# Priming of the scatter semaphore in the Pool program of the attention phase

A Trainium2 kernel in raw Bass, reviewed for correctness before it was run.

## The reference

~~~python
import numpy as np
import jax
import jax.numpy as jnp
def _softmax(x, axis=-1):
    return jax.nn.softmax(x, axis=axis)
def _gelu(x):
    return jax.nn.gelu(x, approximate=True)
def _silu(x):
    return jax.nn.silu(x)
def _sigmoid(x):
    return jax.nn.sigmoid(x)
def _layernorm(x, axis=-1, eps=1e-05):
    m = jnp.mean(x, axis=axis, keepdims=True)
    v = jnp.var(x, axis=axis, keepdims=True)
    return (x - m) / jnp.sqrt(v + eps)
def _scatter_add(tgt, idx, src, axis=0):
    return tgt.at[idx].add(src)
def _segment_sum(src, seg, n):
    return jax.ops.segment_sum(src, seg, n)
kernel_name = 'mk_lm_tower_d1_tok_ids2048_r4_aa84c8'
def setup_inputs(seed: int=0):
    np.random.seed(seed)
    _w = jnp.asarray
    def _rec_inputs():
        import jax
        import jax.numpy as jnp
        _rk = jax.random.key(seed)
        x = jax.random.randint(jax.random.fold_in(_rk, 1), (8, 1024), 0, 12564, jnp.int32)
        return x
    x = _rec_inputs()
    def _L0_tok_setup():
        import jax, jax.numpy as jnp
        import numpy as np
        import math
        VOCAB = 50257
        EMBED_DIM = 512
        N_FREQ = 64
        B, T = (8, 512)
        key = jax.random.key(seed)
        ks = jax.random.split(key, 7)
        token_ids = jax.random.randint(ks[0], (B, T), 0, VOCAB)
        init_freqs = jnp.linspace(0.01, 1.0, N_FREQ)[None, :] * jnp.ones((VOCAB, 1))
        frequencies = init_freqs + jax.random.normal(ks[1], (VOCAB, N_FREQ)) * 0.01
        phases = jax.random.normal(ks[2], (VOCAB, N_FREQ)) * 0.1
        amplitudes = jnp.ones((VOCAB, N_FREQ), dtype=jnp.float32)
        lim = 1.0 / math.sqrt(2 * N_FREQ)
        W_proj = jax.random.uniform(ks[3], (EMBED_DIM, 2 * N_FREQ), minval=-lim, maxval=lim)
        b_proj = jax.random.uniform(ks[4], (EMBED_DIM,), minval=-lim, maxval=lim)
        token_bias = jnp.zeros((VOCAB, EMBED_DIM), dtype=jnp.float32)
        return {'token_ids': token_ids, 'frequencies': frequencies, 'phases': phases, 'amplitudes': amplitudes, 'W_proj': W_proj, 'b_proj': b_proj, 'token_bias': token_bias}
    _L0_tok_all = _L0_tok_setup()
    _L0_tok_in = {k: v for k, v in _L0_tok_all.items() if k in ('frequencies', 'phases', 'amplitudes', 'W_proj', 'b_proj', 'token_bias')}
    del _L0_tok_all
    def _L0_attn_setup():
        import jax, jax.numpy as jnp
        import numpy as np
        D_MODEL = 512
        NUM_HEADS = 16
        HEAD_DIM = D_MODEL // NUM_HEADS
        SCALE = HEAD_DIM ** (-0.5)
        ALPHA = 1.0
        key = jax.random.key(seed)
        ks = jax.random.split(key, 9)
        B, T = (2, 512)
        s = 0.02
        w = lambda k: jax.random.normal(k, (D_MODEL, D_MODEL), jnp.float32) * s
        b = lambda k: jax.random.normal(k, (D_MODEL,), jnp.float32) * s
        return {'x': jax.random.normal(ks[0], (B, T, D_MODEL), jnp.float32), 'q_w': w(ks[1]), 'q_b': b(ks[2]), 'k_w': w(ks[3]), 'k_b': b(ks[4]), 'v_w': w(ks[5]), 'v_b': b(ks[6]), 'o_w': w(ks[7]), 'o_b': b(ks[8])}
    _L0_attn_all = _L0_attn_setup()
    _L0_attn_in = {k: v for k, v in _L0_attn_all.items() if k in ('q_w', 'q_b', 'k_w', 'k_b', 'v_w', 'v_b', 'o_w', 'o_b')}
    del _L0_attn_all
    def _L0_ffn_setup():
        import jax, jax.numpy as jnp
        import numpy as np
        E = 32
        K = 6
        H = 512
        I = 256
        T = 512
        CAP = 192
        SCALE = 1.5
        SWIGLU_LIMIT = 10.0
        key = jax.random.key(seed)
        ks = jax.random.split(key, 9)
        def s(k, shape, fan):
            return jax.random.normal(k, shape, jnp.float32) * fan ** (-0.5)
        return {'x': jax.random.normal(ks[0], (1, T, H), jnp.float32), 'gate_w': s(ks[1], (E, H), H), 'bias': jax.random.normal(ks[2], (E,), jnp.float32) * 0.01, 'w_gate': s(ks[3], (E, I, H), H), 'w_up': s(ks[4], (E, I, H), H), 'w_down': s(ks[5], (E, H, I), I), 'sg': s(ks[6], (I, H), H), 'su': s(ks[7], (I, H), H), 'sd': s(ks[8], (H, I), I)}
    _L0_ffn_all = _L0_ffn_setup()
    _L0_ffn_in = {k: v for k, v in _L0_ffn_all.items() if k in ('gate_w', 'bias', 'w_gate', 'w_up', 'w_down', 'sg', 'su', 'sd')}
    del _L0_ffn_all
    return {'x': x, 'L0_tok_frequencies': _L0_tok_in['frequencies'], 'L0_tok_phases': _L0_tok_in['phases'], 'L0_tok_amplitudes': _L0_tok_in['amplitudes'], 'L0_tok_W_proj': _L0_tok_in['W_proj'], 'L0_tok_b_proj': _L0_tok_in['b_proj'], 'L0_tok_token_bias': _L0_tok_in['token_bias'], 'L0_attn_q_w': _L0_attn_in['q_w'], 'L0_attn_q_b': _L0_attn_in['q_b'], 'L0_attn_k_w': _L0_attn_in['k_w'], 'L0_attn_k_b': _L0_attn_in['k_b'], 'L0_attn_v_w': _L0_attn_in['v_w'], 'L0_attn_v_b': _L0_attn_in['v_b'], 'L0_attn_o_w': _L0_attn_in['o_w'], 'L0_attn_o_b': _L0_attn_in['o_b'], 'L0_ffn_gate_w': _L0_ffn_in['gate_w'], 'L0_ffn_bias': _L0_ffn_in['bias'], 'L0_ffn_w_gate': _L0_ffn_in['w_gate'], 'L0_ffn_w_up': _L0_ffn_in['w_up'], 'L0_ffn_w_down': _L0_ffn_in['w_down'], 'L0_ffn_sg': _L0_ffn_in['sg'], 'L0_ffn_su': _L0_ffn_in['su'], 'L0_ffn_sd': _L0_ffn_in['sd']}
def reference(x, L0_tok_frequencies, L0_tok_phases, L0_tok_amplitudes, L0_tok_W_proj, L0_tok_b_proj, L0_tok_token_bias, L0_attn_q_w, L0_attn_q_b, L0_attn_k_w, L0_attn_k_b, L0_attn_v_w, L0_attn_v_b, L0_attn_o_w, L0_attn_o_b, L0_ffn_gate_w, L0_ffn_bias, L0_ffn_w_gate, L0_ffn_w_up, L0_ffn_w_down, L0_ffn_sg, L0_ffn_su, L0_ffn_sd):
    import jax
    import jax.numpy as jnp
    def _L0_tok_ref(token_ids, frequencies, phases, amplitudes, W_proj, b_proj, token_bias):
        import jax, jax.numpy as jnp
        import numpy as np
        import math
        VOCAB = 50257
        EMBED_DIM = 512
        N_FREQ = 64
        B, T = (8, 512)
        freq = frequencies[token_ids]
        phase = phases[token_ids]
        amp = amplitudes[token_ids]
        Tlen = token_ids.shape[1]
        t = jnp.arange(Tlen, dtype=jnp.float32)
        theta = 2.0 * jnp.pi * freq * t[None, :, None] + phase
        sin_c = amp * jnp.sin(theta)
        cos_c = amp * jnp.cos(theta)
        wave_repr = jnp.concatenate([sin_c, cos_c], axis=-1)
        embedded = jnp.einsum('btf,df->btd', wave_repr, W_proj) + b_proj
        return embedded + token_bias[token_ids]
    def _L0_attn_ref(x, q_w, q_b, k_w, k_b, v_w, v_b, o_w, o_b):
        import jax, jax.numpy as jnp
        import numpy as np
        D_MODEL = 512
        NUM_HEADS = 16
        HEAD_DIM = D_MODEL // NUM_HEADS
        SCALE = HEAD_DIM ** (-0.5)
        ALPHA = 1.0
        B, T, D = x.shape
        H, HD = (NUM_HEADS, HEAD_DIM)
        def proj_split(w, bias):
            y = x @ w.T + bias
            return y.reshape(B, T, H, HD).transpose(0, 2, 1, 3).reshape(B * H, T, HD)
        Q = proj_split(q_w, q_b)
        K = proj_split(k_w, k_b)
        V = proj_split(v_w, v_b)
        S = jnp.einsum('hid,hjd->hij', K, Q) * SCALE
        idx = jnp.arange(T)
        delta = idx[:, None] - idx[None, :]
        decay = jnp.where(delta < 0, 0.0, -delta.astype(jnp.float32) ** ALPHA)
        S = jnp.where(delta < 0, -jnp.inf, S) + decay
        C = jax.nn.softmax(S, axis=-1)
        attn = jnp.einsum('hij,hjd->hid', C, V)
        attn = attn.reshape(B, H, T, HD).transpose(0, 2, 1, 3).reshape(B, T, D)
        return attn @ o_w.T + o_b
    def _L0_ffn_ref(x, gate_w, bias, w_gate, w_up, w_down, sg, su, sd):
        import jax, jax.numpy as jnp
        import numpy as np
        E = 32
        K = 6
        H = 512
        I = 256
        T = 512
        CAP = 192
        SCALE = 1.5
        SWIGLU_LIMIT = 10.0
        B, S, Hd = x.shape
        h = x.reshape(-1, Hd)
        logits = h @ gate_w.T
        scores = jnp.sqrt(jax.nn.softplus(logits))
        _, topk_idx = jax.lax.top_k(scores + bias[None, :], K)
        topk_w = jnp.take_along_axis(scores, topk_idx, axis=1)
        topk_w = topk_w / jnp.sum(topk_w, axis=-1, keepdims=True)
        topk_w = topk_w * SCALE
        eid = topk_idx.reshape(-1)
        onehot = jax.nn.one_hot(eid, E, dtype=jnp.int32)
        pos = jnp.cumsum(onehot, axis=0) - 1
        pos = jnp.take_along_axis(pos, eid[:, None], axis=1)[:, 0]
        valid = pos < CAP
        pos = jnp.where(valid, pos, CAP)
        h_rep = jnp.repeat(h, K, axis=0)
        xb = jnp.zeros((E, CAP + 1, Hd), x.dtype).at[eid, pos].set(h_rep)
        g = jnp.einsum('ech,eih->eci', xb, w_gate)
        u = jnp.einsum('ech,eih->eci', xb, w_up)
        inter = jax.nn.silu(g) * u
        yb = jnp.einsum('eci,ehi->ech', inter, w_down)
        w_slot = jnp.where(valid, topk_w.reshape(-1), 0.0)
        y = yb[eid, pos] * w_slot[:, None]
        routed = y.reshape(-1, K, Hd).sum(axis=1)
        si = jax.nn.silu(h @ sg.T) * (h @ su.T)
        si = jnp.clip(si, -SWIGLU_LIMIT, SWIGLU_LIMIT)
        shared = si @ sd.T
        return (routed + shared).reshape(B, S, Hd)
    h = _L0_tok_ref(x, L0_tok_frequencies, L0_tok_phases, L0_tok_amplitudes, L0_tok_W_proj, L0_tok_b_proj, L0_tok_token_bias)
    h = h + _L0_attn_ref(_layernorm(h, axis=-1), L0_attn_q_w, L0_attn_q_b, L0_attn_k_w, L0_attn_k_b, L0_attn_v_w, L0_attn_v_b, L0_attn_o_w, L0_attn_o_b)
    h = h + _L0_ffn_ref(_layernorm(h, axis=-1), L0_ffn_gate_w, L0_ffn_bias, L0_ffn_w_gate, L0_ffn_w_up, L0_ffn_w_down, L0_ffn_sg, L0_ffn_su, L0_ffn_sd)
    return h
_drawn_inputs = setup_inputs
def setup_inputs(seed=0):
    import zlib
    import numpy as np
    out = dict(_drawn_inputs(seed))
    spreads = {'L0_tok_amplitudes': (1.0, 0.2), 'L0_tok_token_bias': (0.0, 0.1)}
    factors = {'L0_attn_q_b': 64.0, 'L0_attn_k_b': 14.194}
    for name, (base, spread) in spreads.items():
        noise = np.random.default_rng([zlib.crc32(name.encode()), seed]).standard_normal(out[name].shape)
        drawn = base * np.exp(spread * noise) if base else spread * noise
        out[name] = jnp.asarray(drawn.astype(out[name].dtype))
    for name, factor in factors.items():
        out[name] = (out[name] * factor).astype(out[name].dtype)
    return out
~~~

## The kernel before

This version failed with a semaphore race:

~~~text
SemaphoreRace: Pool (I-1563) waits for semaphore $131 a_consts_made >= 1, which can be met by Pool (I-1560) (incremented it to 1) and also by Activation (I-4261) (incremented it to 3): on hardware the wait may pass after either.
~~~

Parts that the change does not touch are left out, as marked.

~~~python
from contextlib import ExitStack
from dataclasses import dataclass
import concourse.bass as bass
from concourse import mybir
F32 = mybir.dt.float32
BF16 = mybir.dt.bfloat16
I32 = mybir.dt.int32
U32 = mybir.dt.uint32
ALU = mybir.AluOpType
ACT = mybir.ActivationFunctionType
AXX = mybir.AxisListType.X
EXP_LN_TABLES = "natural_log_exp_and_others"
P = 128
NB, T = 8, 1024
D = 512
DC = D // P
NF = 64
H, HD = 16, 32
G = H * HD // P
HG = H // G
NT = T // P
E, TOPK, INNER, CAP = 32, 6, 256, 192
MC = INNER // P
HALF = T // 2
SCALE = HD ** -0.5
ROUTED_SCALE = 1.5
LIMIT = 10.0
EPS = 1e-5
NROW = NF * 3 + D
XROW = D + 1 + E
TOKENS = NB * T
SLOT_T = CAP // 2
NEG = -1e30
# ... lines 34 to 37 left out
def wait_apart(eng, sem, value, passed):
    wait_from_1(eng, sem, value)
    eng.sem_inc(passed, 1)
class Chain:
    def __init__(self, eng, sem, before):
# ... lines 43 to 50 left out
TWO_PI = 6.283185307179586
ROUND = 12582912.0
# ... lines 53 to 55 left out
PI_BELOW = 3.1415925
def embed(nc, io, dram):
    with ExitStack() as ctx:
        def sb(name, shape, dt=F32):
            return ctx.enter_context(nc.sbuf_tensor("e_" + name, shape, dt))
        def sem(name):
            return ctx.enter_context(nc.semaphore("e_" + name))
# ... lines 63 to 90 left out
        ps_wave = [ctx.enter_context(nc.psum_tensor(f"e_ps_wave{p}", [P, 512], F32)) for p in range(2)]
        ps_hid = [ctx.enter_context(nc.psum_tensor(f"e_ps_hid{p}", [P, 512], F32)) for p in range(2)]
        ps_tr = [ctx.enter_context(nc.psum_tensor(f"e_ps_tr{p}", [P, 512], F32)) for p in range(2)]
# ... lines 94 to 117 left out
        DVE_STEPS = 8 + 2 * NT + 1
        N_CONSTS = 9
        TWO = 2
        block = ctx.enter_context(nc.Block())
        @block.sync
        def _(sp):
            for p in range(2):
                sp.sem_inc(hidden_out[p], 16)
                sp.sem_inc(normed_out[p], 16)
            for dst, src in ((w_proj, io["w_projT"]), (ident, io["c_ident"]), (b_proj, io["b_proj"]),
                             (b_out, io["o_b"]), (position, io["c_position"]), (index_all, io["xT"]),
# ... lines 129 to 149 left out
        @block.gpsimd
        def _(pool):
            nc.gpsimd.memset(half_pi[:], TWO_PI / 4)
            nc.gpsimd.memset(eps[:], EPS)
            nc.gpsimd.memset(one_row[:], 1.0)
            nc.gpsimd.memset(empty_slots[:], 0.0).then_inc(slots_set, 1)
            pool.wait_ge(consts_in, 16 * N_CONSTS)
            pool.wait_ge(slots_set, 1)
            nc.gpsimd.tensor_copy(empty_slots[:, :, D], spare[:]).then_inc(slots_set, 1)
            def gather(pair, p):
                b = pair * 2 + p
                pool.wait_ge(rows_free[p], pair + 1)
                nc.gpsimd.tensor_copy(index[:, p, :], index_all[:, bass.ds(b * NT, NT)]).then_inc(index_done, 1)
                wait_apart(pool, index_done, b + 1, passed)
                for t in range(NT):
                    nc.gpsimd.indirect_dma_start(
                        rows[p][:, t, :], None, io["table"],
                        bass.IndirectOffsetOnAxis(ap=index[:, p, t:t + 1], axis=0)).then_inc(rows_in[p], 16)
            def add_output_bias(pair, p):
                b = pair * 2 + p
                for t in range(NT):
                    pool.wait_ge(normed_done, NT * b + t + 1)
                    nc.gpsimd.tensor_tensor(hidden[p][:, t, :], hidden[p][:, t, :], b_out[:],
                                            ALU.add).then_inc(residual_done, 1)
            for p in range(2):
                gather(0, p)
            pool.wait_ge(b_out_done, 1)
            with pool.Fori(0, NB // 2 - 1) as pair:
                for p in range(2):
                    gather(pair + 1, p)
# ... lines 180 to 183 left out
        def _(dve):
            for p in range(2):
                dve.sem_inc(rows_free[p], 1)
            dve.sem_inc(hidden_done, TWO)
            dve.wait_ge(consts_in, 16 * N_CONSTS)
            nc.vector.tensor_copy(v_b_all[:], v_b[:].unsqueeze(2).broadcast_to((P, G, P))).then_inc(v_b_spread, 1)
            dve.wait_ge(v_b_turned, 1)
            nc.vector.tensor_tensor(b_out[:], ps_tr[0][:], b_out[:], ALU.add).then_inc(b_out_done, 1)
            with dve.Fori(0, NB // 2) as pair:
                for p in range(2):
# ... lines 194 to 229 left out
                    nc.vector.tensor_copy(deviation[:], moments[:, :, 1]).then_inc(variance_done, 1)
                    dve.sem_inc(rows_free[p], 1)
                    dve.wait_ge(deviation_done, b + 1)
                    chain.done(nc.vector.reciprocal(deviation[:], deviation[:]))
# ... lines 234 to 240 left out
        def _(act):
            act.sem_inc(waves_t_done, 1)
            act.sem_inc(normed_t_done, TWO)
            with act.Fori(0, NB // 2) as pair:
                for p in range(2):
# ... lines 246 to 265 left out
        def _(pe):
            pe.sem_inc(tr_ps_full, 4)
            pe.sem_inc(wave_ps_full, TWO)
            pe.sem_inc(hid_ps_full, 1)
            pe.wait_ge(consts_in, 16 * N_CONSTS)
            pe.wait_ge(slots_set, 1)
# ... lines 272 to 298 left out
GROUPS = [(half, j) for half in range(2) for j in range(NT * (half + 1) // 2)]
N_GROUPS = len(GROUPS)
HALF_GROUPS = NT // 2
ROW_TILES = [(i, 0) for i in range(NT)] + [(i, 1) for i in range(NT // 2, NT)]
ITEMS = HG * N_GROUPS
RING = 6
N_PROBS = 2 * HG
ADDS = HG * (N_GROUPS - 2)
EARLY_ADDS = HG * (HALF_GROUPS - 1)
SOFT_LEAST = 2.0 ** -62
PIECES = HALF // P
QUARTERS = 4
FINAL = G * NB
SHIFT = 5
PROJECTIONS = [("q", 0), ("k", 0), ("q", 1), ("k", 1), ("v", 0), ("v", 1)]
N_PROJ = len(PROJECTIONS)
A, B, C = range(3)
PROJECT_AT = {0: ((2, A), (3, A), (3, C), (4, C), (7, C), (9, C)),
# ... lines 317 to 319 left out
OUT_AT = ((0, A), (0, C), (1, C), (2, C), (6, A), (7, A), (8, A), (9, A))
QUARTER_AT = ((("turn", 0), 4, A), (("turn", 1), 4, B), (("route", 0), 5, C), (("up", 0), 6, C), (("up", 1), 8, C),
              (("place", 0), 10, C), (("down", 0), 11, A), (("down", 1), 11, C))
LATE_SUMS_AT, LATE_MAXIMA_AT, EARLY_SUMS_AT, EARLY_MAXIMA_AT = (1, A), (1, B), (5, A), (5, B)
LATE_DIVIDE, EARLY_DIVIDE = (1, 2, 3, 4), (6, 8, 9, 10)
N_PROLOGUE = 2 * N_PROJ + 1
# ... lines 326 to 375 left out
FIRST_BATCH = batch(0, N_PROLOGUE, first=True)
AFTER_FIRST = N_PROLOGUE + uses_of(FIRST_BATCH)
PER_BATCH = uses_of(batch(1, AFTER_FIRST, t=0))
LAST_BATCH = batch(NB - 1, AFTER_FIRST + PER_BATCH * (NB - 2), t=NB - 2, last=True)
AFTER_LAST = AFTER_FIRST + PER_BATCH * (NB - 2) + uses_of(LAST_BATCH)
N_QUARTER = len(QUARTER_AT)
EPILOGUE_SUMS = AFTER_LAST
EPILOGUE_OUT = EPILOGUE_SUMS + 1
EPILOGUE_QUARTERS = EPILOGUE_OUT + NT
# ... lines 385 to 391 left out
            step(st)
    for st in LAST_BATCH:
        step(st)
def attend(nc, io, dram):
    with ExitStack() as ctx:
        def sb(name, shape, dt=F32):
            return ctx.enter_context(nc.sbuf_tensor("a_" + name, shape, dt))
        def ps(name):
            return ctx.enter_context(nc.psum_tensor("a_" + name, [P, 512], F32))
        def sem(name):
            return ctx.enter_context(nc.semaphore("a_" + name))
        q_w, k_w, v_w, o_w = (sb(n, [P, DC, D]) for n in ("q_w", "k_w", "v_w", "o_w"))
        sg, su = (sb(n, [P, DC, INNER]) for n in ("sg", "su"))
        sd = sb("sd", [P, MC, D])
        router_w = sb("router_w", [P, DC, E])
        q_b, k_b = sb("q_b", [P, G]), sb("k_b", [P, G])
        router_b = sb("router_b", [P, E])
        ident, ident_b = sb("ident", [P, P]), sb("ident_b", [P, P], BF16)
        ones_b = sb("ones_b", [P, P], BF16)
        ones = sb("ones", [P, HD])
        before_b, mask_b = sb("before_b", [P, P], BF16), sb("mask_b", [P, P], BF16)
        experts_row = sb("experts_row", [P, E])
        token = sb("token", [P, 2])
        decay = sb("decay", [P, T])
        key_shift = sb("key_shift", [P, T], BF16)
        q_t, k_t = ([sb(f"{n}_t{g}", [P, T]) for g in range(G)] for n in "qk")
        values = [sb(f"values{g}", [P, NT, P]) for g in range(G)]
        normed_t = sb("normed_t", [P, DC, T])
        first_probs = [[sb(f"first_probs{half}{h}", [P, HALF]) for h in range(HG)] for half in range(2)]
        probs = [sb(f"probs{k}", [P, HALF]) for k in range(N_PROBS)]
        attn_t = sb("attn_t", [P, G, T])
        sum_inv = [sb(f"sum_inv{half}", [P, HALF]) for half in range(2)]
        row_max = sb("row_max", [P, NT, HG, 2])
        unused = sb("unused", [P, HG, HALF], BF16)
        max_cols = sb("max_cols", [P, NT, P], BF16)
        row_shift = [sb(f"row_shift{p}", [P, T], BF16) for p in range(2)]
        residual = [sb(f"residual{j}", [P, D]) for j in range(2)]
        hidden = [sb(f"hidden{j}", [P, D]) for j in range(2)]
        rows = [sb(f"rows{p}", [P, 2, XROW]) for p in range(2)]
        rows_t = sb("rows_t", [P, DC, 2 * P])
        stats, moments = sb("stats", [P, 2, 6]), sb("moments", [P, 2, 2])
        rstd, variance, square = sb("rstd", [P, 2]), sb("variance", [P, 2]), sb("square", [P, 2])
        gate_e, gate_up = sb("gate_e", [P, 2 * P]), sb("gate_up", [P, 4 * P])
        inner_t = sb("inner_t", [P, MC, 2 * P])
        minus_abs, plus, soft_w, soft_ln, soft, score, chosen = (
            sb(n, [P, 2, E]) for n in ("minus_abs", "plus", "soft_w", "soft_ln", "soft", "score", "chosen"))
        soft_e, ranked = minus_abs, soft
        top, top_at, top_f = sb("top", [P, 2, 8]), sb("top_at", [P, 2, 8], U32), sb("top_f", [P, 2, 8])
        is_top = sb("is_top", [P, 2, TOPK, E], BF16)
        at_top = gate_up[:, 0:2 * TOPK * E].rearrange("p (j k e) -> p j k e", j=2, k=TOPK)
        place, over = sb("place", [P, 2, TOPK]), sb("over", [P, 2, TOPK])
        place_i = [sb(f"place_i{p}", [P, 2, TOPK], I32) for p in range(2)]
        total, total_inv = sb("total", [P, 2]), sb("total_inv", [P, 2])
        chosen_b, counts_b = sb("chosen_b", [P, 2, E], BF16), sb("counts_b", [P, 2, E], BF16)
        counts = sb("counts", [P, E])
        ps_ring = [ps(f"ps_ring{k}") for k in range(RING)]
        ps_heads = ps("ps_heads")
        ps_dense = ps("ps_dense")
        consts_in, consts_made, normed_in = sem("consts_in"), sem("consts_made"), sem("normed_in")
        dense_full, dense_free = sem("dense_full"), sem("dense_free")
        rows_full, rows_done, max_done = sem("rows_full"), sem("rows_done"), sem("max_done")
        scores_full, exp_done, attended, added = (sem(n) for n in ("scores_full", "exp_done", "attended", "added"))
        heads_taken, sums_inverted, heads_done = sem("heads_taken"), sem("sums_inverted"), sem("heads_done")
        residual_in, residual_out = ([sem(f"{n}{j}") for j in range(2)] for n in ("residual_in", "residual_out"))
        hidden_in, out_stored = ([sem(f"{n}{j}") for j in range(2)] for n in ("hidden_in", "out_stored"))
        tail_step = sem("tail_step")
        var_done, rstd_log, rstd_guessed, normed_done = (
            sem(n) for n in ("var_done", "rstd_log", "rstd_guessed", "normed_done"))
        gate_e_done, inner_done = sem("gate_e_done"), sem("inner_done")
        minus_abs_done, soft_e_done, soft_ln_done, soft_done, root_log, root_guessed = (
            sem(n) for n in ("minus_abs_done", "soft_e_done", "soft_ln_done", "soft_done", "root_log", "root_guessed"))
        counted, placed, scattered, rows_free = (sem(n) for n in ("counted", "placed", "scattered", "rows_free"))
        passed = sem("passed")
        consts = [(q_w, "q_w"), (k_w, "k_w"), (v_w, "v_w"), (o_w, "o_w"), (sg, "sg"), (su, "su"), (sd, "sd"),
                  (router_w, "router_w"), (q_b, "q_b"), (k_b, "k_b"), (router_b, "router_b"),
                  (ident, "c_ident"), (experts_row, "c_experts"), (token, "c_token"), (decay, "c_decay")]
        before_f = probs[0][:, 0:P]
        key_shift_f = attn_t[:, 0, :]
        max_cols_f = attn_t[:, 1, :].rearrange("p (i m) -> p i m", i=NT)
        N_CONSTS = len(consts) + 3
        N_MADE = 3
        FREE = 16
        SCATTERS = 16 * 2 * TOPK
        TAIL_STEPS = 49
        def shape(m):
            half, j = GROUPS[m]
            i0 = max(half * HALF, j * P)
            return half, j, i0, (half + 1) * HALF - i0
        def row_shape(k):
            i, c = ROW_TILES[k]
            return i, c, c * HALF, min((i + 1) * P, (c + 1) * HALF) - c * HALF
        def score_bank(m, h):
            return ps_ring[(2 * HG * m + h) % RING]
        def row_bank(k, h):
            return ps_ring[(2 * HG * k + HG + h) % RING]
        def probs_of(m, h):
            half, j = GROUPS[m]
            if j == 0:
                return first_probs[half][h]
            return probs[(HG * later(m) + h) % N_PROBS]
        def later(m):
            return m - 1 if m < HALF_GROUPS else m - 2
        def group_of_later(k):
            return k + 1 if k < HALF_GROUPS - 1 else k + 2
        def half_tiles(half):
            return slice(half * NT // 2, (half + 1) * NT // 2)
        def half_cols(half):
            return slice(half * HALF, (half + 1) * HALF)
        block = ctx.enter_context(nc.Block())
        @block.sync
        def _(sp):
            out_rows = io["out"][0:TOKENS, :].rearrange("(b t) d -> b t d", b=NB)
            for j in range(2):
                sp.sem_inc(out_stored[j], FREE)
            for dst, name in consts:
                sp.dma_start(dst[:], io[name]).then_inc(consts_in, 16)
            sp.dma_start(before_f, io["c_before"]).then_inc(consts_in, 16)
            sp.dma_start(key_shift_f, io["c_key_shift"]).then_inc(consts_in, 16)
            sp.dma_start(max_cols_f, io["c_max_cols"]).then_inc(consts_in, 16)
            def load_normed(b):
                sp.dma_start(normed_t[:], dram["normed_t"][b]).then_inc(normed_in, 16)
            def tile_rows(i):
                return slice(i * P, (i + 1) * P)
            def load_residual(t, i):
                j = i % 2
                wait_from_1(sp, residual_out[j], 16 * (NT // 2 * t + i // 2))
                sp.dma_start(residual[j][:], dram["hidden"][t, tile_rows(i), :]).then_inc(residual_in[j], 16)
            def store_residual(t, i, n):
                sp.wait_ge(dense_free, n + 1)
                sp.dma_start(dram["hidden"][t, tile_rows(i), :], residual[i % 2][:]).then_inc(residual_out[i % 2], 16)
            def load_hidden(t, q, j):
                sp.wait_ge(out_stored[j], FREE + 16 * (QUARTERS * t + q))
                sp.wait_ge(residual_out[j], 16 * (NT // 2 * t + q + 1))
                sp.dma_start(hidden[j][:], dram["hidden"][t, tile_rows(2 * q + j), :]).then_inc(hidden_in[j], 16)
            def store_out(t, q, j, n):
                sp.wait_ge(dense_free, n + 1)
                sp.dma_start(out_rows[t, tile_rows(2 * q + j), :], hidden[j][:]).then_inc(out_stored[j], 16)
            def store_residuals(t, number):
                for i in range(NT):
                    store_residual(t, i, number(i))
                    if i + 2 < NT:
                        load_residual(t, i + 2)
                    if i < 2:
                        load_hidden(t, 0, i)
            def step(st):
                if st.t is not None and st.g == 0:
                    store_residuals(st.t, lambda i: st.number("out", i))
                if st.g == 1 and st.projects and not (isinstance(st.b, int) and st.b == NB - 1):
                    sp.wait_ge(dense_full, st.number("v", 1) + 1)
                    load_normed(st.b + 1)
                if st.t is not None:
                    for j in range(2):
                        store_out(st.t, st.g, j, st.number("down", j))
                    if st.g + 1 < QUARTERS:
                        for j in range(2):
                            load_hidden(st.t, st.g + 1, j)
                if st.g == G - 1:
                    for i in range(2):
                        load_residual(st.b, i)
            load_normed(0)
            for_batches(sp, step)
            store_residuals(NB - 1, lambda i: EPILOGUE_OUT + i)
            for q in range(QUARTERS):
                for j in range(2):
                    store_out(NB - 1, q, j, epilogue_use(q, "down", j))
                if q + 1 < QUARTERS:
                    for j in range(2):
                        load_hidden(NB - 1, q + 1, j)
            for j in range(2):
                sp.wait_ge(out_stored[j], FREE + 16 * QUARTERS * NB)
                sp.wait_ge(residual_out[j], 16 * NT // 2 * NB)
            sp.wait_ge(scattered, FREE + SCATTERS * (QUARTERS * NB + 1))
        @block.gpsimd
        def _(pool):
            slot_rows = dram["slots"].rearrange("e c x -> (e c) x")
            pool.sem_inc(scattered, FREE)
            pool.sem_inc(placed, 1)
            nc.gpsimd.memset(ones_b[:], 1.0)
            nc.gpsimd.memset(ones[:], 1.0)
            nc.gpsimd.memset(rows[1][:], 0.0)
            nc.gpsimd.memset(place_i[1][:], E * CAP)
            nc.gpsimd.memset(row_max[:], NEG)
            nc.gpsimd.memset(counts[:], 0.0).then_inc(consts_made, 1)
            pool.wait_ge(consts_made, 1)
            def add_probs(st, m):
                half, j, i0, width = shape(m)
                if j == 0:
                    return
                if j == 1:
                    pool.wait_ge(attended, N_GROUPS * st.s + m)
                at = slice(HALF - width, HALF)
                for h in range(HG):
                    pool.wait_ge(exp_done, ITEMS * st.s + HG * m + h + 1)
                    wait_from_1(pool, added, ADDS * st.s + HG * (later(m) - 1) + h + 1)
                    total_of = first_probs[half][h][:, at]
                    nc.gpsimd.tensor_tensor(total_of, total_of, probs_of(m, h)[:, 0:width], ALU.add).then_inc(added, 1)
            def scatter_one(p, k):
                j, choice = k // TOPK, k % TOPK
                nc.gpsimd.indirect_dma_start(
                    slot_rows, bass.IndirectOffsetOnAxis(ap=place_i[p][:, j, choice:choice + 1], axis=0), rows[p][:, j, :],
                    None, bounds_check=E * CAP - 1, oob_is_err=False).then_inc(scattered, 16)
            def scatter_through(count):
                pool.wait_ge(scattered, FREE + SCATTERS * count)
            def step(st):
                for m in range(N_GROUPS):
                    add_probs(st, m)
                    if st.t is None:
                        continue
                    x = QUARTERS * st.t + st.g
                    if m == 1:
                        scatter_through(x)
                        pool.sem_inc(rows_free, 1)
                        wait_apart(pool, placed, x + 1, passed)
                    for k in range(2 * TOPK):
                        if m == 1 + k * (N_GROUPS - 1) // (2 * TOPK):
                            scatter_one((st.g + 1) % 2, k)
            for_batches(pool, step)
            for q in range(QUARTERS + 1):
                x = QUARTERS * (NB - 1) + q
                scatter_through(x)
                pool.sem_inc(rows_free, 1)
                wait_apart(pool, placed, x + 1, passed)
                for k in range(2 * TOPK):
                    scatter_one((q + 1) % 2, k)
        @block.scalar
        def _(act):
            act.preload_act_table_set(EXP_LN_TABLES)
            act.wait_ge(consts_in, 16 * N_CONSTS)
            nc.scalar.mul(q_b[:], q_b[:], SCALE).then_inc(consts_made, 1)
            act.wait_ge(consts_made, N_MADE)
            def take_projection(g, kind, half, n):
                act.wait_ge(dense_full, n + 1)
                into, bias, scale = (q_t, q_b, SCALE) if kind == "q" else (k_t, k_b, 1.0)
                nc.scalar.activation(into[g][:, half_cols(half)], ps_dense[:], ACT.Identity, bias=bias[:, g:g + 1],
                                     scale=scale).then_inc(dense_free, 1)
            def soften(st, m, h):
                width = shape(m)[3]
                if h == 0 and GROUPS[m][1] > 0:
                    k = later(m) - 2
                    if k >= 0:
                        act.wait_ge(attended, N_GROUPS * st.s + group_of_later(k) + 1)
                    elif not st.first:
                        act.wait_ge(attended, N_GROUPS * (st.s - 1) + group_of_later(k + N_GROUPS - 2) + 1)
                    if k >= 0 or not st.first:
                        act.wait_ge(added, ADDS * st.s + HG * (k + 1))
                act.wait_ge(scores_full, ITEMS * st.s + HG * m + h + 1)
                nc.scalar.activation(probs_of(m, h)[:, 0:width], score_bank(m, h)[:, 0:width], ACT.Exp).then_inc(exp_done, 1)
            def take_heads(s, g, half, outs_through=None):
                if outs_through is not None:
                    act.wait_ge(dense_full, outs_through + 1)
                act.wait_ge(attended, N_GROUPS * s + (N_GROUPS if half else HALF_GROUPS))
                nc.scalar.activation(attn_t[:, g, half_cols(half)], ps_heads[:], ACT.Identity).then_inc(heads_taken, 1)
            def take_sums(s, half, n):
                wait_from_1(act, heads_done, 2 * s + half - 1)
                act.wait_ge(dense_full, n + 1)
                nc.scalar.activation(sum_inv[half][:], ps_dense[:], ACT.Identity).then_inc(dense_free, 1)
            def guess_rstd(x):
                act.wait_ge(var_done, x + 1)
                nc.scalar.activation(rstd[:], variance[:], ACT.Ln).then_inc(rstd_log, 1)
                act.wait_ge(rstd_log, x + 1)
                nc.scalar.activation(rstd[:], rstd[:], ACT.Exp, scale=-0.5).then_inc(rstd_guessed, 1)
            def take_turned(j, n):
                act.wait_ge(dense_full, n + 1)
                nc.scalar.activation(rows_t[:, :, j * P:(j + 1) * P], ps_dense[:].rearrange("p (c m) -> p c m", c=DC),
                                     ACT.Identity).then_inc(dense_free, 1)
            def soften_gate(x, m, n):
                if m > 0:
                    act.wait_ge(inner_done, MC * x + m)
                act.wait_ge(dense_full, n + 1)
                nc.scalar.activation(gate_e[:], ps_dense[:, 0:2 * P], ACT.Exp, scale=-1.0).then_inc(gate_e_done, 1)
                nc.scalar.activation(gate_up[:], ps_dense[:], ACT.Identity).then_inc(dense_free, 1)
            def soft_plus(x):
                act.wait_ge(minus_abs_done, x + 1)
                nc.scalar.activation(soft_e[:], minus_abs[:], ACT.Exp).then_inc(soft_e_done, 1)
                act.wait_ge(soft_e_done, x + 1)
                nc.scalar.activation(soft_ln[:], soft_e[:], ACT.Ln, bias=1.0).then_inc(soft_ln_done, 1)
            def guess_root(x):
                act.wait_ge(soft_done, x + 1)
                nc.scalar.activation(score[:], soft[:], ACT.Ln).then_inc(root_log, 1)
                act.wait_ge(root_log, x + 1)
                nc.scalar.activation(score[:], score[:], ACT.Exp, scale=0.5).then_inc(root_guessed, 1)
            def take_dense(st, slot, gap):
                for kind, arg, k in st.uses[slot][gap]:
                    n = st.base + k
                    if kind in ("q", "k"):
                        take_projection((st.g + 2) % G, kind, arg, n)
                    elif kind == "sums":
                        take_sums(st.s - 1 if arg else st.s, arg, n)
                    elif kind == "turn":
                        take_turned(arg, n)
                    elif kind == "up":
                        soften_gate(QUARTERS * st.t + st.g, arg, n)
            def step(st):
                for m in range(N_GROUPS):
                    soften(st, m, 0)
                    soften(st, m, 1)
                    take_dense(st, m, A)
                    soften(st, m, 2)
                    soften(st, m, 3)
                    if m == 0 and not st.first:
                        take_heads(st.s - 1, (st.g - 1) % G, 1)
                    if m == HALF_GROUPS:
                        take_heads(st.s, st.g, 0, st.number("out", NT // 2 - 1) if st.g == 0 and st.t is not None else None)
                    if st.t is not None:
                        x = QUARTERS * st.t + st.g
                        if m == (3 if st.g == 0 else 2):
                            guess_rstd(x)
                        if m == 6:
                            soft_plus(x)
                        if m == 7:
                            guess_root(x)
                    take_dense(st, m, B)
                    take_dense(st, m, C)
            def quarter(q):
                x = QUARTERS * (NB - 1) + q
                guess_rstd(x)
                for j in range(2):
                    take_turned(j, epilogue_use(q, "turn", j))
                soft_plus(x)
                soften_gate(x, 0, epilogue_use(q, "up", 0))
                guess_root(x)
                soften_gate(x, 1, epilogue_use(q, "up", 1))
            for n, (kind, half) in enumerate(PROJECTIONS * 2):
                if kind != "v":
                    take_projection(n // N_PROJ, kind, half, n)
            for_batches(act, step)
            take_heads(FINAL - 1, G - 1, 1)
            take_sums(FINAL - 1, 1, EPILOGUE_SUMS)
            for q in range(QUARTERS):
                quarter(q)
        @block.vector
        def _(dve):
            dve.wait_ge(consts_in, 16 * N_CONSTS)
            nc.vector.tensor_copy(ident_b[:], ident[:])
            nc.vector.tensor_copy(before_b[:], before_f)
            nc.vector.tensor_scalar(mask_b[:], before_f, NEG, None, ALU.mult)
            nc.vector.tensor_copy(key_shift[:], key_shift_f)
            nc.vector.tensor_copy(max_cols[:], max_cols_f).then_inc(consts_made, 1)
            dve.wait_ge(consts_made, N_MADE)
            def take_values(g, half, n):
                dve.wait_ge(dense_full, n + 1)
                nc.vector.tensor_copy(values[g][:, half_tiles(half), :],
                                      ps_dense[:].rearrange("p (t m) -> p t m", m=P)).then_inc(dense_free, 1)
            def row_maxima(s, k):
                i, c, j0, width = row_shape(k)
                at = T - P - i * P + j0
                for h in range(HG):
                    wait_apart(dve, rows_full, ITEMS * s + HG * k + h + 1, passed)
                    nc.vector.tensor_tensor_reduce(unused[:, h, 0:width], row_bank(k, h)[:, 0:width],
                                                   decay[:, at:at + width], 1.0, NEG, ALU.add, ALU.max,
                                                   row_max[:, i, h, c:c + 1]).then_inc(rows_done, 1)
            def maxima(s, half):
                dve.wait_ge(rows_done, ITEMS * s + HG * (N_GROUPS if half else HALF_GROUPS))
                tiles = half_tiles(half)
                cols = max_cols[:, tiles, :].rearrange("p i (h d) -> p i h d", d=HD)[:, :, :, 0]
                nc.vector.tensor_tensor(cols, row_max[:, tiles, :, 0], row_max[:, tiles, :, 1], ALU.max).then_inc(max_done, 1)
            def take_maxima(p, half, n):
                dve.wait_ge(dense_full, n + 1)
                nc.vector.tensor_copy(row_shift[p][:, half_cols(half)], ps_dense[:]).then_inc(dense_free, 1)
            def divide_heads(s, g, half, piece, n):
                cols = slice(piece * P, (piece + 1) * P)
                heads = attn_t[:, g, half * HALF + piece * P:half * HALF + (piece + 1) * P]
                dve.wait_ge(dense_free, n + 1)
                nc.vector.reciprocal(sum_inv[half][:, cols], sum_inv[half][:, cols]).then_inc(sums_inverted, 1)
                dve.wait_ge(heads_taken, 2 * s + half + 1)
                dve.wait_ge(sums_inverted, PIECES * (2 * s + half) + piece + 1)
                instruction = nc.vector.tensor_tensor(heads, heads, sum_inv[half][:, cols], ALU.mult)
                if piece == PIECES - 1:
                    instruction.then_inc(heads_done, 1)
            def add_residual(t, i, n):
                dve.wait_ge(residual_in[i % 2], 16 * (NT // 2 * t + i // 2 + 1))
                dve.wait_ge(dense_full, n + 1)
                nc.vector.tensor_tensor(residual[i % 2][:], ps_dense[:], residual[i % 2][:], ALU.add).then_inc(dense_free, 1)
            def take_stats(x, chain):
                for j in range(2):
                    dve.wait_ge(hidden_in[j], 16 * (x + 1))
                    chain.done(nc.vector.bn_stats(stats[:, j, :], hidden[j][:]))
                chain.wait_apart(passed)
                for j in range(2):
                    chain.done(nc.vector.bn_aggr(moments[:, j, :], stats[:, j, :]))
                chain.wait()
                nc.vector.tensor_scalar(variance[:], moments[:, :, 1], EPS, None, ALU.add).then_inc(var_done, 1)
            def normalise(x, p, chain):
                dve.wait_ge(rstd_guessed, x + 1)
                chain.done(nc.vector.tensor_tensor(square[:], rstd[:], rstd[:], ALU.mult))
                chain.wait()
                chain.done(nc.vector.tensor_tensor(square[:], square[:], variance[:], ALU.mult))
                chain.wait()
                chain.done(nc.vector.tensor_scalar(square[:], square[:], -0.5, 1.5, ALU.mult, ALU.add))
                chain.wait()
                chain.done(nc.vector.tensor_tensor(rstd[:], rstd[:], square[:], ALU.mult))
                chain.wait()
# ... lines 784 to 1141 left out
DEEP = 4
def experts(nc, io, dram):
    with ExitStack() as ctx:
        def sb(name, shape, dt=F32):
            return ctx.enter_context(nc.sbuf_tensor("x_" + name, shape, dt))
        def sem(name):
            return ctx.enter_context(nc.semaphore("x_" + name))
# ... lines 1149 to 1158 left out
        ps_turn, ps_y = ([ctx.enter_context(nc.psum_tensor(f"x_{n}{k}", [P, 512], F32)) for k in range(2)]
                         for n in ("ps_turn", "ps_y"))
        ps_up = [[ctx.enter_context(nc.psum_tensor(f"x_ps_up{p}{m}", [P, 512], F32)) for m in range(MC)] for p in range(2)]
# ... lines 1162 to 1301 left out
        @block.gpsimd
        def _(pool):
            def add(e, p, known):
                wait_apart(pool, y_done, 2 * (e + 1), passed)
                wait_apart(pool, added, 32 * e, passed)
                for j in range(2):
                    nc.gpsimd.indirect_dma_start(
                        io["out"], bass.IndirectOffsetOnAxis(ap=index[p][:, j:j + 1], axis=0), y[p][:, j, :],
                        None, compute_op=ALU.add).then_inc(added, 16)
            for_experts(pool, add)
            pool.wait_ge(added, 32 * E)
def build(nc, io):
    dram = {
        "hidden": nc.dram_tensor("d_hidden", (NB, T, D), F32, kind="Internal").ap(),
        "normed_t": nc.dram_tensor("d_normed_t", (NB, P, DC, T), F32, kind="Internal").ap(),
        "slots": nc.dram_tensor("d_slots", (E, CAP, XROW), F32, kind="Internal").ap(),
# ... lines 1318 to 1364 left out
def kernel(**inputs):
# ... lines 1366 to 1369 left out
    io = {name: nc.dram_tensor(name, v.shape, mybir.dt.from_np(v.dtype), kind="ExternalInput").ap()
          for name, v in arrays.items()}
    io["out"] = nc.dram_tensor("out", (TOKENS + CAP, D), F32, kind="ExternalOutput").ap()
# ... lines 1373 to 1376 left out
~~~

## The change

The Pool engine's slot scatters are counted on `scattered`, and every wait on it carries an offset of `FREE` = 16 so that the first trip has something to pass on. The change supplies that offset with a real scatter instead of a sequencer increment. `scatter_one(1, 0)` is issued once before the batches, with indices that `place_i[1]` holds out of range, so it stores nothing and adds 16 on completion. All increments of `scattered` then come from the same kind of DMA, and the later counts stay as they were.

~~~diff
--- before.py
+++ after.py
@@ -563,9 +563,8 @@
             sp.wait_ge(scattered, FREE + SCATTERS * (QUARTERS * NB + 1))
         @block.gpsimd
         def _(pool):
             slot_rows = dram["slots"].rearrange("e c x -> (e c) x")
-            pool.sem_inc(scattered, FREE)
             pool.sem_inc(placed, 1)
             nc.gpsimd.memset(ones_b[:], 1.0)
             nc.gpsimd.memset(ones[:], 1.0)
             nc.gpsimd.memset(rows[1][:], 0.0)
@@ -604,8 +603,9 @@
                         wait_apart(pool, placed, x + 1, passed)
                     for k in range(2 * TOPK):
                         if m == 1 + k * (N_GROUPS - 1) // (2 * TOPK):
                             scatter_one((st.g + 1) % 2, k)
+            scatter_one(1, 0)
             for_batches(pool, step)
             for q in range(QUARTERS + 1):
                 x = QUARTERS * (NB - 1) + q
                 scatter_through(x)
~~~

## The check

The check is the build for the chip, then a run in the instruction-level simulator with its race detector on. The run must end, and the outputs must be finite and agree with the reference within bounds. The ways it can end:

A. it passes
B. a data race: two accesses to the same memory (SBUF, PSUM or DRAM) that nothing orders, a PSUM bank conflict among them
C. a semaphore race: a wait that different increments can meet, or an increment or clear that is not ordered with a wait and can change what the wait sees
D. deadlock or hang: instructions wait on each other for ever, whether the build finds the cycle, the simulator stops, or the run times out
E. NaN or inf turns up in an output or on the way
F. wrong values: finite, but they differ from the reference by more than the check allows
G. a read of memory that was never written or still holds another tile's data, or an access out of bounds
H. the build refuses the kernel: no space, an operand or instruction that the hardware rules do not allow, or a check of the builder such as low-precision accumulation
I. the chip stops the program with an error

## The review, before the run

**What the edit does to `scattered`.** The removed `pool.sem_inc(scattered, FREE)` gave 16. The added `scatter_one(1, 0)` ends in `.then_inc(scattered, 16)`, which also gives 16.

Each quarter issues `2 * TOPK` = 12 scatters, or 192. `N_GROUPS` is 4 + 8 = 12, and `1 + k * 11 // 12` for k = 0..11 runs from 1 to 11, so every k is issued exactly once.

Quarters with `st.t` set number 4 × 7 = 28, and the epilogue adds 5. The total is 16 + 33 × 192 = 6352. SP's last wait is `FREE + SCATTERS * (QUARTERS * NB + 1)` = 16 + 192 × 33 = 6352. This closes.

**Partial counts.** `scatter_through(x)` always asks for the sum of everything issued so far, so no later DMA can fill in for an earlier one. The first call asks for 16, which only the priming scatter can supply. Safe.

**Operands of the priming scatter.** `place_i[1]` is memset to `E * CAP` = 6144 and the bound is 6143 with `oob_is_err=False`, so no row is stored. `rows[1]` is memset to 0.0. Both memsets precede the counts memset whose completion the Pool waits on. The same dummy operands already serve the first quarter, where `(st.g + 1) % 2` is 1. Safe as data, provided the wait means what it is taken to mean.

**Reuse of `rows` and `place_i`.** `rows_free` is raised only after `scatter_through(x)`, so the priming read ends before the Pool gives the buffers up. Safe as far as the shown code goes.

**DRAM `slots`.** The first scatter now comes at the start of the phase, nearer to the clearing of the slots in the embedding phase. The clearing stores are not shown. The scatter stores nothing, and the phases are separate blocks, so the risk is small.

**`placed`.** It still gets its `pool.sem_inc(placed, 1)`. The first wait there is `x + 1` = 1. Unchanged.

**`consts_made`, which deserves the least trust.** Three engines add 1 to it:
- Pool: `nc.gpsimd.memset(counts[:], 0.0).then_inc(consts_made, 1)`
- Activation: `nc.scalar.mul(q_b[:], q_b[:], SCALE).then_inc(consts_made, 1)`
- Vector: `nc.vector.tensor_copy(max_cols[:], max_cols_f).then_inc(consts_made, 1)`

Activation and Vector wait for `N_MADE` = 3. That is sound, because the total is 3 and only all three increments reach it.

The Pool waits for 1: `pool.wait_ge(consts_made, 1)`. Any one of the three increments reaches 1. Activation and Vector wait only on `consts_in` before theirs, and `consts_in` is fed by SP's loads. Nothing makes them come after the Pool's wait, and nothing makes them come after the Pool's memset.

In simulated time the Pool is very likely first, since several megabytes of constants load before the other two start. The detector reports the ordering that is not guaranteed, whatever order it observed. This is the pair named in the failure of the version before: the Pool's increment to 1 and Activation's to 3.

The diff touches none of these lines. It adds no edge from the Pool's wait to Activation or Vector, and the new scatter signals only `scattered`.

It also makes the weak wait matter more. The DMA issued soon after it reads `place_i[1]` and `rows[1]`. If Activation's increment let the wait pass, the wait would not show that the memset had landed before that scatter. A Pool-only semaphore for the memsets, or a wait for `N_MADE`, would have removed the ambiguity.

**Other failures before that point.** The call is well formed and `scatter_one` is defined above it, so the build has no new reason to refuse. No wait loses its increment, so no hang is expected. Numerics are untouched.

Chances: A 3%, B 3%, C 90%, D 1%, E 0.5%, F 0.5%, G 1%, H 0.5%, I 0.5%.

Forecast: C

## The result

The version failed with a semaphore race.

~~~text
SemaphoreRace: DVE (I-6861) increments semaphore 131:a_consts_made from 1 to 2 and is not ordered after Pool (I-1562)'s wait for it >= 1, which can be met by Pool (I-1559) (incremented it to 1) and also by this update: on hardware the wait may pass after either.
~~~

## The repair

A later version passed the same check. Against the failing version:

~~~diff
--- before.py
+++ after.py
@@ -565,19 +565,19 @@
         def _(pool):
             slot_rows = dram["slots"].rearrange("e c x -> (e c) x")
             pool.sem_inc(placed, 1)
             nc.gpsimd.memset(ones_b[:], 1.0)
             nc.gpsimd.memset(ones[:], 1.0)
             nc.gpsimd.memset(rows[1][:], 0.0)
             nc.gpsimd.memset(place_i[1][:], E * CAP)
             nc.gpsimd.memset(row_max[:], NEG)
             nc.gpsimd.memset(counts[:], 0.0).then_inc(consts_made, 1)
-            pool.wait_ge(consts_made, 1)
+            pool.wait_ge(consts_made, N_MADE)
             def add_probs(st, m):
                 half, j, i0, width = shape(m)
                 if j == 0:
                     return
                 if j == 1:
                     pool.wait_ge(attended, N_GROUPS * st.s + m)
                 at = slice(HALF - width, HALF)
                 for h in range(HG):
                     pool.wait_ge(exp_done, ITEMS * st.s + HG * m + h + 1)
~~~

## Why

`consts_made` is raised by three engines, once each:

- Pool: `nc.gpsimd.memset(counts[:], 0.0).then_inc(consts_made, 1)`
- Activation: `nc.scalar.mul(q_b[:], q_b[:], SCALE).then_inc(consts_made, 1)`
- Vector: `nc.vector.tensor_copy(max_cols[:], max_cols_f).then_inc(consts_made, 1)`

The Pool then runs `pool.wait_ge(consts_made, 1)`. Its purpose is to know that the Pool's own memsets have landed. The value 1 does not say that, because whichever of the three increments comes first reaches it.

Activation and Vector each wait only for `act.wait_ge(consts_in, 16 * N_CONSTS)` or its Vector twin before they increment. `consts_in` is fed by SP's loads, which do not wait for the Pool. So no edge places either increment after the Pool's memset or after the Pool's wait.

In the run the Pool came first: "incremented it to 1". Vector's increment then took the value "from 1 to 2". The detector found that increment "not ordered after" the Pool's wait, so on hardware it could have been the one that met the wait. It could equally have arrived first.

The other two waits on the semaphore in the code shown ask for `N_MADE` = 3. The three increments total 3, so only all of them together reach it, and no subset can stand in for another. Those waits are sound.

The change under test did not touch any of this. It replaced `pool.sem_inc(scattered, FREE)` by `scatter_one(1, 0)`, which adds the same 16 to `scattered`. The version before had failed on the same semaphore and the same Pool wait, with Activation as the other party. The instruction numbers of the Pool's increment and wait are each one lower in the second message, which fits the one `sem_inc` removed ahead of them.

The repair is one line: `pool.wait_ge(consts_made, 1)` becomes `pool.wait_ge(consts_made, N_MADE)`. Passing it now needs all three increments, the Pool's among them, so the Pool knows that its memsets are complete. This cures the fault; it does not merely hide it.

It adds no cycle. Activation and Vector increment before they wait for 3, and neither needs anything from the Pool before its increment in the code shown. The price is that the Pool starts its loop only after the constants have loaded and both other engines have raised `consts_made`.

The priming scatter does not appear in the repair's diff, and that version passed with it outside the changed lines. It is not this fault, and by itself it did not cure it.

A separate semaphore raised only by the Pool's memset would also remove the ambiguity and keep the Pool from waiting on the other engines, as long as the other engines' waits still cover the Pool's memsets (not run).

The evidence does not settle why the detector named Activation in one run and Vector in the next, nor why the wording differs. It also does not show whether the removed `sem_inc` on `scattered` would pass the check once `consts_made` is repaired.

## On a chip

Harm on a chip is not shown: if Activation or Vector raised `consts_made` first, the Pool could go on to `scatter_one(1, 0)` without the wait having shown that the memsets of `place_i[1]` and `rows[1]` had landed. The Trainium skill's "GPSIMD Engine Reference" says consecutive Pool instructions are no barrier between the Q7 cores, so that page gives no ground for taking program order on the Pool as a substitute for the wait. The run showed the Pool's increment first, and the other two engines must wait for all the constants to load, so the bad order looks unlikely; no chip run is shown.

## The review in hindsight

The forecast was right, and for the cause that the tool reported. The step that decided it was to list every increment of `consts_made` and hold each wait value against the total: "Activation and Vector wait for `N_MADE` = 3. That is sound" against "Any one of the three increments reaches 1."

It then checked whether the diff added an ordering edge and found none: "The diff touches none of these lines." That mattered because the change works on another semaphore, `scattered`, whose counts the review showed to close at 6352.

It also separated observed order from guaranteed order: the Pool being "very likely first" did not make the wait safe. The message bears this out, with the Pool's increment to 1 and the report raised all the same.

The review did not say whether Activation or Vector would be named. The code gave no ground for choosing between them. One of the two remedies it offered, "a wait for `N_MADE`", is the repair that passed.

## What to carry to other kernels

When several engines increment one semaphore by the same amount each, as here by 1, a wait for less than the total does not by itself say whose work is done, unless something else orders the increments; consider a wait for the full count, checking that no later increment can make it up, or a semaphore for each producer. An engine that waits for its own increment on a shared semaphore is the easy case to overlook, because in the observed order it may be met by the right one, as here. When a change follows a semaphore failure, check that it alters the semaphore named in the message or adds an order between the instructions named: tidying another semaphore without adding such an order leaves the race where it was.
